# A change to a kernel

A Trainium2 kernel in raw Bass. Each change is traced through the code before it is run; then its result is given, and at the end why.

## The inputs

The reference program's inputs, by name, type and shape:

~~~text
L0_attn_x: float32 [4, 512, 256]
L0_attn_Wq: float32 [256, 256]
L0_attn_bq: float32 [256]
L0_attn_Wk: float32 [256, 256]
L0_attn_bk: float32 [256]
L0_attn_Wv: float32 [256, 256]
L0_attn_bv: float32 [256]
L0_attn_Wo: float32 [256, 256]
L0_attn_bo: float32 [256]
L0_ffn_Wc: float32 [512, 256]
L0_ffn_temperature: float32 []
L0_ffn_genes: float32 [512, 32]
L0_ffn_Wd: float32 [256, 32]
L0_ffn_Wu: float32 [256, 32]
L0_ffn_norm_w: float32 [256]
L0_ffn_scale: float32 []
L1_attn_w_qkv: float32 [768, 256]
L1_attn_w_swiglu: float32 [2048, 256]
L1_attn_w_out: float32 [256, 1024]
L1_ffn_gate_w: float32 [16, 256]
L1_ffn_w_gate_up: float32 [16, 256, 352]
L1_ffn_w_down: float32 [16, 176, 256]
L1_ffn_shared_gate_up: float32 [256, 704]
L1_ffn_shared_down: float32 [352, 256]
~~~

## The kernel

This version passes the check below. Parts that the changes do not touch are left out, as marked.

~~~python
from contextlib import ExitStack
import numpy as np
import concourse.bass as bass
from concourse import mybir
F32 = mybir.dt.float32
F32R = mybir.dt.float32r
U32 = mybir.dt.uint32
ALU = mybir.AluOpType
ACT = mybir.ActivationFunctionType
AX = mybir.AxisListType.X
P = 128
NB = 4
T = 512
D = 256
NT = T // P
E = 16
EPS = 2.0 ** -23
LN_EPS = 1e-5
LOWEST = -3.4e38
TILES = 47
TW = 48
EW = 2 * 352 + 2 * D
V_BQ, V_BK, V_BV, V_BO, V_NW, V_SC, V_TP = 0, 2, 4, 6, 8, 10, 11
C_LN, C_LNR, C_RMS = 0, 1, 2
C_ID, C_MEAN, C_TRI, C_IOTA, C_TOK, CW = 8, 136, 264, 392, 520, 536
class Queue:
    def __init__(self, name, sem, clock):
        self.name, self.sem, self.clock = name, sem, clock
        self.n, self.ops, self.seen, self.time = 0, [], {}, 0.0
        self.table, self.tick, self.warm, self.slow, self.matmul = None, (0, 0), False, None, None
    def wait(self, *tokens):
        for t in tokens:
            if t is None:
                continue
            self.time = max(self.time, self.clock.get((id(t[0]), t[1]), 0.0))
            sem, value = t
            if self.seen.get(id(sem), 0) < value:
                self.seen[id(sem)] = value
                self.ops.append(lambda e, s=sem, v=value: e.wait_ge(s, v))
    def table_for(self, f):
        for needs, name in (((ACT.Ln,), "natural_log_exp_and_others"), ((ACT.Silu,), "silu_and_others"), ((ACT.Tanh,), "exp_and_others"),
                            ((ACT.Exp,), "natural_log_exp_and_others")):
            if f in needs and self.table not in {ACT.Ln: ("natural_log_exp_and_others",), ACT.Silu: ("silu_and_others",),
                                                 ACT.Tanh: ("exp_and_others", "silu_and_others"),
                                                 ACT.Exp: ("exp_and_others", "natural_log_exp_and_others")}[f]:
                self.ops.append(lambda e: e.preload_act_table_set(name))
                self.table = name
                self.time += 1.28
                return
# ... lines 50 to 70 left out
    def met(self, token, late=0.0):
        t = self.time + late + 0.1
        self.clock[id(token[0]), token[1]] = t
        self.clock["latest"] = max(self.clock["latest"], t)
        return token
    def do(self, waits, fn, *args, **named):
        if self.name == "act":
            self.table_for(args[2])
        self.wait(*waits)
        self.n += 1
        self.spend(fn, args, named)
        self.ops.append(lambda e: fn(*args, **named).then_inc(self.sem, 1))
        return self.met((self.sem, self.n))
    def run(self, waits, fn, *args, **named):
        if self.name == "act":
            self.table_for(args[2])
        self.wait(*waits)
        self.spend(fn, args, named)
        self.ops.append(lambda e: fn(*args, **named))
    def dma(self, waits, out, in_, sem, count):
        self.wait(*waits)
        self.ops.append(lambda e: e.dma_start(out, in_).then_inc(sem, 16))
        return self.met((sem, 16 * count), 2.5)
    def now(self):
        return (self.sem, self.n)
    def play(self, e):
        for op in self.ops:
            op(e)
BLOCKED = "blocked"
class Place:
    def __init__(self, t, r=None, sem=None):
        self.t, self.r, self.sem, self.turns, self.free, self.held = t, r, sem, 0, [], False
    def done(self, *tokens):
        assert self.held
        self.free, self.held = list(tokens), False
class Ring:
    def __init__(self, places):
        self.order = list(places)
    def take(self):
        for i, p in enumerate(self.order):
            if not p.held:
                self.order.append(self.order.pop(i))
                p.held = True
                return p
        return None
def take(*rings):
    while True:
        for r in rings:
            p = r.take()
            if p:
                return p
        yield BLOCKED
class Streams:
    def __init__(self, clock, pe):
        self.clock, self.pe, self.all = clock, pe, []
    def add(self, gen, bias=0.0, time=None, filler=False, parent=None):
        s = {"gen": gen, "time": self.clock["latest"] if time is None else time, "bias": bias, "parent": parent,
             "children": 0, "blocked": False, "filler": filler}
        self.all.append(s)
        return s
    def key(self, s):
        return (max(s["time"], self.pe.time) if s["filler"] else s["time"]) + s["bias"]
    def step(self):
        ready = [s for s in self.all if not s["children"] and not s["blocked"]]
        assert ready, "every stream stands by"
        s = min(ready, key=self.key)
        self.clock["latest"] = s["time"]
        y = next(s["gen"], "end")
        s["time"] = self.clock["latest"]
        if y == BLOCKED:
            s["blocked"] = True
        else:
            for o in self.all:
                if o["blocked"]:
                    o["blocked"] = False
                    o["time"] = max(o["time"], s["time"] - 2)
        if y == "end":
            self.all.remove(s)
            p = s["parent"]
            if p:
                p["children"] -= 1
                p["time"] = max(p["time"], s["time"])
        elif isinstance(y, list):
            s["children"] = len(y)
            for g in y:
                self.add(g, s["bias"], s["time"], s["filler"], s)
    def run(self, *until):
        while any(s in self.all for s in until):
            self.step()
def build(nc, x, vec, cst, wqkv0, wo0, wc, genes, wdu, wqkv1, wsg, wout, gate, sgu, sdn, gu, dn, part_d, out):
    with ExitStack() as ctx:
        base = nc.sbuf_base + (-nc.sbuf_base) % 32
        arena = ctx.enter_context(nc.sbuf_tensor("arena", [P, 53180], F32))
        at = [0]
        def put(name, words, dt=F32, parts=P):
            t = nc.alloc_sbuf_tensor_at(name, [parts, words], dt, offset=base + 4 * at[0])
            at[0] += words + (-words) % 8
            assert at[0] <= 53180, at
            return t
        def sem(name):
            return ctx.enter_context(nc.semaphore(name))
        clock = {"latest": 0.0}
        pe, act, dve, pool, sp = (Queue(n, sem(f"s_{n}"), clock) for n in ("pe", "act", "dve", "pool", "sp"))
        V, A, G, M = nc.vector, nc.scalar, nc.gpsimd, nc.tensor
        pe.matmul, dve.slow = M.matmul, V.reciprocal
        bank_ring = Ring([Place(ctx.enter_context(nc.psum_tensor(f"bank{i}", [P, 512], F32))) for i in range(8)])
        def bank():
            return take(bank_ring)
        W = {}
        def weight(name, ap, words, parts=P):
            W[name] = (put("w_" + name, words, parts=parts), sem("d_" + name), ap)
        def slot(name):
            o = at[0]
            f = put(name, 1024)
            r = nc.alloc_sbuf_tensor_at(name + "r", [P, 1024], F32R, offset=base + 4 * o)
            return Place(f[:, :].rearrange("p (c t) -> p c t", c=2), r[:, :].rearrange("p (c t) -> p c t", c=2))
        for name, ap, words in (("wqkv0", wqkv0, 1536), ("wc", wc, 1024), ("wo0", wo0, 512), ("genes", genes, 384)):
            weight(name, ap, words)
        weight("wdu", wdu, 512, 96)
        wdu_r = put("wdu_r", 512, F32R, 96)
        weight("wqkv1", wqkv1, 1536)
        front_slots = Ring([slot(f"sf{i}") for i in range(8)])
        route_slots = Ring(front_slots.order[5:])
        assert at[0] <= 12 * EW
        at[0] = 12 * EW
        late_slots = Ring([slot(f"sl{i}") for i in range(4)])
        at[0] = E * EW
        mw = nc.alloc_sbuf_tensor_at("mw", [P, E * EW], F32, offset=base)
        s_mw = [sem(f"d_mw{i}") for i in range(8)]
        slots = Ring([slot(f"sg{i}") for i in range(4)])
        h_slots = Ring([slot(f"sh{i}") for i in range(4)])
        weight("cst", cst, CW)
        weight("vec", vec, 12)
        weight("gate", gate, 2 * E)
        pairs = {n: (put(n + "_h", k, F32R), put(n + "_l", k, F32R)) for n, k in (("wsg", 4096), ("wout", 2048), ("sgu", 1408), ("sdn", 768))}
        res = put("rows", 16 * D)
        rows_ = res[:, :].rearrange("p (i d) -> p i d", d=D)
        misc = put("misc", 64)
        m8s = [put(f"m8{i}", 32) for i in range(2)]
        nbs = [put(f"nb{i}", 8) for i in range(2)]
        g_m = put("g_m", 4)
        g_s = put("g_s", 64)
        g_8 = put("g_8", 32)
        g_i = put("g_i", 32, U32)
        g_f = put("g_f", 8)
        hot = put("hot", 2 * 256)
        gval = put("gval", 32)
        slot_i = put("slot_i", 32, U32)
        slot_q = put("slot_q", 64, U32)
        slot_f = put("slot_f", 64)
        tab = put("tab", TW, U32)
        eoff = put("eoff", TW, U32)
        e_n = put("e_n", 96)
        e_u = put("e_u", 32, U32)
        def cells(name, n, words, parts=P):
            return Ring([Place(put(f"{name}{i}", words, parts=parts)) for i in range(n)])
        def dma_cells(name, n, words):
            r = cells(name, n, words)
            for i, p in enumerate(r.order):
                p.sem = sem(f"d_{name}{i}")
            return r
        xg = dma_cells("xg", 3, D)
        m_xt = cells("m_xt", 2, D)
        m_h = cells("m_h", 3, 176)
        m_ht = cells("m_ht", 2, D, 88)
        m_y = dma_cells("m_y", 2, D)
        s_x = [sem(f"d_x{i}") for i in range(NB)]
        s_xn = [sem(f"d_xn{i}") for i in range(NB)]
        s_st = [sem(f"d_st{i}") for i in range(9)]
        s_out = [sem(f"d_out{i}") for i in range(NB)]
        s_part = sem("d_part")
        s_ga = [sem(f"d_ga{i}") for i in range(32)]
        xn_d = nc.dram_tensor("xn_rows", (NB * T, D), F32).ap()
        y_d = nc.dram_tensor("y_rows", (TILES * P, D), F32).ap()
        c_t = W["cst"][0]
        ident = c_t[:, C_ID:C_ID + P]
        mean = c_t[:, C_MEAN:C_MEAN + P]
        tri = c_t[:, C_TRI:C_TRI + P]
        iota = c_t[:, C_IOTA:C_IOTA + P]
        tokid = c_t[:, C_TOK:C_TOK + 16]
        def w(name, inner=None):
            t = W[name][0][:, :]
            return t if inner is None else t.rearrange("p (c n) -> p c n", n=inner)
        def pair(name, inner):
            return [t[:, :].rearrange("p (c n) -> p c n", n=inner) for t in pairs[name]]
        def arrived(name):
            return (W[name][1], 16)
        def col(i):
            return w("vec")[:, i:i + 1]
        def con(i):
            return c_t[:, i:i + 1]
        def load(name):
            t, s, ap = W[name]
            sp.dma([], t[:, :], ap, s, 1)
        def product(out_, terms, *waits):
            pe.wait(*waits)
            for i, (a, b) in enumerate(terms):
                first, last = i == 0, i == len(terms) - 1
                if last:
                    return pe.do([], M.matmul, out_, a, b, start=first, stop=last)
                pe.run([], M.matmul, out_, a, b, start=first, stop=last)
        def three(ah, al, bh, bl):
            return [(ah, bh), (al, bh), (ah, bl)]
        def wide(ap):
            return ap[:, None, :].broadcast_to([P, 2, T])
        def split(src, t, *rings):
            h = yield from take(*rings)
            l = yield from take(*rings)
            for c in range(2):
                t1 = act.do([t, *h.free], A.activation, h.r[:, c, :], src[:, c, :], ACT.Copy)
                yield
                t2 = pool.do([t1, *l.free], G.tensor_tensor, l.r[:, c, :], src[:, c, :], h.r[:, c, :].bitcast(F32), ALU.subtract)
                yield
            return h, l, t2
        def chain(*gens):
            for g in gens:
                yield from g
        FR = [front_slots, late_slots, slots, h_slots]
        def norm(src, t_src, fold):
            m = yield from bank()
            sq = yield from take(*FR)
            if fold:
                t = pool.do([*t_src, *sq.free], G.tensor_tensor, sq.t[:, 0, :], src[:, 0, :], src[:, 1, :], ALU.add)
                yield
                t = product(m.t[:, :], [(mean, sq.t[:, 0, :])], t, *m.free)
                yield
            else:
                t = product(m.t[:, :], [(mean, src[:, c, :]) for c in range(2)], *t_src, *m.free)
                yield
            xc = yield from take(*FR)
            t_xc = dve.do([t, *xc.free], V.tensor_tensor, xc.t, src, wide(m.t[:, :]), ALU.subtract)
            yield
            m.done(t_xc)
            yield
            t = act.do([t_xc, t, *sq.free], A.activation, sq.t, xc.t, ACT.Square)
            yield
            v = yield from bank()
            if fold:
                t = pool.do([t], G.tensor_tensor, sq.t[:, 0, :], sq.t[:, 0, :], sq.t[:, 1, :], ALU.add)
                yield
                t = product(v.t[:, :], [(mean, sq.t[:, 0, :])], t, *v.free)
                yield
            else:
                t = product(v.t[:, :], [(mean, sq.t[:, c, :]) for c in range(2)], t, *v.free)
                yield
            sq.done(t)
            yield
            r = yield from take(*FR)
            act.do([t, *r.free], A.activation, r.t[:, 0, :], v.t[:, :], ACT.Ln, bias=con(C_LN))
            yield
            t = act.do([], A.activation, r.t[:, 1, :], v.t[:, :], ACT.Ln, bias=con(C_LNR), scale=1.0 + EPS)
            yield
            v.done(t)
            t_r = act.do([t], A.activation, r.t, r.t, ACT.Exp, scale=-0.5)
            yield
            return xc, t_xc, r, t_r
        def scan(dst, src, init, *waits):
            for c in range(2):
                t = dve.do(waits, V.tensor_tensor_scan, dst[:, c, :], src[:, c, :], src[:, c, :], init, ALU.add, ALU.bypass)
            return t
        xsl, xtok = {}, {}
        def fetch(b):
            s = yield from take(*FR)
            xsl[b] = s
            xtok[b] = sp.dma(s.free, s.t, x[b], s_x[b], 1)
            yield
        em_free, top_last, scaled = [None, None], [None, None], [None, None]
        t_mgate = [None]
        state = {}
        def front(b, fold=True):
            yield from fetch(b)
            src, t_src = xsl[b], xtok[b]
            m8, nb = m8s[b % 2], nbs[b % 2]
            xc, t_xc, r, t_r = yield from norm(src.t, [t_src, arrived("cst")], fold)
            xn = yield from take(*FR)
            xnn = yield from take(*FR)
            t_xn = dve.do([t_r, *xn.free], V.tensor_tensor, xn.t, xc.t, wide(r.t[:, 0, :]), ALU.mult)
            yield
            for c in range(2):
                t_xnn = dve.do([arrived("vec"), *xnn.free], V.scalar_tensor_tensor, xnn.t[:, c, :], xc.t[:, c, :], col(V_NW + c), r.t[:, 1, :], ALU.mult, ALU.mult)
                yield
            xc.done(t_xnn)
            r.done(t_xnn)
            yield
            ets = [(yield from take(*FR)), (yield from take(*FR))]
            last, t_q = {}, [None]
            def top(i):
                b_ = yield from bank()
                t = product(b_.t[:, :], [(xnn.t[:, c, i * P:(i + 1) * P], w("wc", 512)[:, c, :]) for c in range(2)], arrived("wc"), t_xnn, *b_.free)
                yield
                wk = yield from take(*FR)
                wt, em = wk.t[:, 0, :], wk.t[:, 1, :]
                t = dve.do([t, top_last[b % 2]], V.max, m8[:, 0:8], b_.t[:, :])
                yield
                t1 = dve.do([t, t_it, em_free[b % 2]], V.tensor_scalar, nb[:, 0:1], m8[:, 0:1], nit, None, ALU.mult)
                yield
                t = dve.do([*wk.free], V.match_replace, wt, m8[:, 0:8], b_.t[:, :], LOWEST)
                yield
                t_e = act.do([t1, t], A.activation, em, b_.t[:, :], ACT.Exp, bias=nb[:, 0:1], scale=it)
                yield
                em_free[b % 2] = t_e
                b_.done(t_e)
                yield
                for k in range(1, 4):
                    t = dve.do([t], V.max, m8[:, 8 * k:8 * k + 8], wt)
                    yield
                    t = dve.do([t], V.match_replace, wt, m8[:, 8 * k:8 * k + 8], wt, LOWEST)
                    yield
                t = dve.do([t, t_e], V.scalar_tensor_tensor, em, wt, LOWEST / 1.1, em, ALU.is_le, ALU.mult, accum_out=nb[:, 1:2])
                yield
                top_last[b % 2] = t
                t = dve.do([t, scaled[b % 2]], V.reciprocal, nb[:, 2:3], nb[:, 1:2])
                yield
                t = pool.do([t], G.tensor_scalar, em, em, nb[:, 2:3], 1.0, ALU.mult, ALU.mult)
                yield
                scaled[b % 2] = t
                yield
                b_ = yield from bank()
                pe.wait(t, *b_.free)
                for g in range(4):
                    t = pe.do([], M.transpose, b_.t[:, g * P:(g + 1) * P], em[:, g * P:(g + 1) * P], ident)
                wk.done(t)
                for h in range(2):
                    last["et"] = act.do([t, *ets[h].free], A.activation, ets[h].t[:, :, i * P:(i + 1) * P],
                                        b_.t[:, h * 2 * P:(h + 1) * 2 * P].rearrange("p (g t) -> p g t", g=2), ACT.Copy)
                    yield
                b_.done(last["et"])
                yield
            def project(j):
                b_ = yield from bank()
                t = product(b_.t[:, :], [(w("wqkv0", 768)[:, c, j * P:(j + 1) * P], xn.t[:, c, :]) for c in range(2)],
                            arrived("wqkv0"), t_xn, *b_.free)
                return b_, t
            def phi(j0, bias):
                ph = yield from take(*FR)
                rl = yield from take(*FR)
                for j in range(2):
                    b_, t = yield from project(j0 + j)
                    t_q[0] = t
                    act.do([t, arrived("vec"), *ph.free], A.activation, ph.t[:, j, :], b_.t[:, :], ACT.Exp, bias=col(bias + j))
                    yield
                    t = act.do([*rl.free], A.activation, rl.t[:, j, :], b_.t[:, :], ACT.Relu, bias=col(bias + j))
                    yield
                    b_.done(t)
# ... lines 415 to 419 left out
            def attend():
                phk, t_phk = yield from phi(2, V_BK)
                pv = yield from take(*FR)
                for j in range(2):
                    b_, t = yield from project(4 + j)
                    t_pv = dve.do([t, t_phk, *pv.free], V.scalar_tensor_tensor, pv.t[:, j, :], b_.t[:, :], col(V_BV + j), phk.t[:, j, :], ALU.add, ALU.mult)
                    yield
                    b_.done(t_pv)
                    yield
                phk.done(t_pv)
                kv = yield from take(*FR)
                t_kv = scan(kv.t, pv.t, 0.0, t_pv, *kv.free)
                pv.done(t_kv)
                phq, t_phq = yield from phi(0, V_BQ)
                xn.done(t_q[0])
                t = dve.do([t_phq, t_kv], V.scalar_tensor_tensor, kv.t, phq.t, 0.25, kv.t, ALU.mult, ALU.mult)
                yield
                phq.done(t)
                last["ctx"] = (kv, t)
                yield
            def tops():
                for i in range(NT):
                    yield from top(i)
            yield [attend(), tops()]
            kv, t_ctx = last["ctx"]
            t_et = last["et"]
            b_ = yield from bank()
            t = product(b_.t[0:96, :], [(w("genes", 96)[:, g, :], ets[g // 2].t[:, g % 2, :]) for g in range(4)], arrived("genes"), t_et, *b_.free)
            yield
            for s in ets:
                s.done(t)
            x_ = yield from take(*FR)
            xr_ = x_.r[0:96, 0, :]
            t = act.do([t, *x_.free], A.activation, xr_, b_.t[0:96, :], ACT.Copy)
            yield
            t_ex = dve.do([t], V.tensor_tensor, x_.r[64:96, 0, :], b_.t[64:96, :], x_.r[64:96, 0, :].bitcast(F32), ALU.subtract)
            yield
            b_.done(t_ex)
            yield
            th = yield from take(*FR)
            up = yield from take(*FR)
            for j in range(2):
                d_ = yield from bank()
                u_ = yield from bank()
                t = product(d_.t[:, :], [(wdu_r[:, j * P:(j + 1) * P], xr_)], t_wdu[0], t_ex, *d_.free)
                yield
                t_t = act.do([t, *th.free], A.activation, th.t[:, j, :], d_.t[:, :], ACT.Tanh)
                yield
                d_.done(t_t)
                t = product(u_.t[:, :], [(wdu_r[:, D + j * P:D + (j + 1) * P], xr_)], *u_.free)
                yield
                t_up = dve.do([t, t_t, *up.free], V.scalar_tensor_tensor, up.t[:, j, :], u_.t[:, :], col(V_SC), th.t[:, j, :], ALU.mult, ALU.mult)
                yield
                u_.done(t_up)
                yield
            x_.done(t)
            th.done(t_up)
            t_up = pool.do([t_up], G.tensor_tensor, up.t, up.t, xnn.t, ALU.mult)
            yield
            xnn.done(t_up)
            x1 = yield from take(*FR)
            t_up = pool.do([t_up], G.tensor_tensor, up.t, up.t, src.t, ALU.add)
            yield
            src.done(t_up)
            for j in range(2):
                b_ = yield from bank()
                t = product(b_.t[:, :], [(w("wo0", D)[:, c, j * P:(j + 1) * P], kv.t[:, c, :]) for c in range(2)], arrived("wo0"), t_ctx, *b_.free)
                yield
                t_x1 = dve.do([t, t_up, *x1.free], V.scalar_tensor_tensor, x1.t[:, j, :], b_.t[:, :], col(V_BO + j), up.t[:, j, :], ALU.add, ALU.add)
                yield
                b_.done(t_x1)
            kv.done(t)
            up.done(t_x1)
            yield
            xc, t_xc, r, t_r = yield from norm(x1.t, [t_x1], fold)
            xn2 = yield from take(*FR)
            xr = yield from take(*FR)
            t_xr = dve.do([t_r, *xr.free], V.tensor_tensor, xr.t, xc.t, wide(r.t[:, 1, :]), ALU.mult)
            yield
            t_xn2 = dve.do([*xn2.free], V.tensor_tensor, xn2.t, xc.t, wide(r.t[:, 0, :]), ALU.mult)
            yield
            xc.done(t_xn2)
            r.done(t_xn2)
            t_s = pool.do([t_xn2], G.tensor_tensor, x1.t, x1.t, xn2.t, ALU.add)
            yield
            yield
            raw = []
            for j in range(2):
                b_ = yield from bank()
                t = product(b_.t[:, :], [(w("wqkv1", 768)[:, c, j * P:(j + 1) * P], xr.t[:, c, :]) for c in range(2)], arrived("wqkv1"), t_xr, *b_.free)
                yield
                raw.append((b_, t))
            yield
            homes = [(late_slots, slots), (slots, late_slots)][b % 2][:1 + (b < 2)]
            def turned():
                t_w = []
                for srct, t0, dst in ((xn2, t_xn2, None), (x1, t_s, rows_)):
                    o = (yield from take(*FR)) if dst is None else None
                    for h in range(2):
                        b_ = yield from bank()
                        pe.wait(t0, *b_.free)
                        for n in range(4):
                            i, c = 2 * h + n // 2, n % 2
                            t = pe.do([], M.transpose, b_.t[:, n * P:(n + 1) * P], srct.t[:, c, i * P:(i + 1) * P], ident)
                        if o:
                            t1 = act.do([t, *o.free], A.activation, o.t[:, h, :], b_.t[:, :], ACT.Copy)
                            yield
                        else:
                            t1 = act.do([t], A.activation, dst[:, 4 * b + 2 * h:4 * b + 2 * h + 2, :], b_.t[:, :].rearrange("p (i d) -> p i d", d=D), ACT.Copy)
                            yield
                        b_.done(t1)
                        yield
                    last["turned"] = last.get("turned") or t
                    if o:
                        t2 = sp.dma([t1], xn_d[b * T:(b + 1) * T, :].rearrange("(i p) d -> p i d", p=P), o.t.rearrange("p h (i d) -> p (h i) d", d=D), s_xn[b], 1)
                        o.done(t2)
                        t_w.append(t2)
                    else:
                        x1.done(t)
                        state["rows", b] = t1
                state["xn", b] = t_w[0]
            def gates():
                while b and ("hot", b - 1) not in state:
                    yield BLOCKED
                t_before = state.get(("hot", b - 1))
                b_ = yield from bank()
                pe.wait(arrived("gate"), t_xn2, *b_.free)
                for i in range(NT):
                    t = product(b_.t[:, i * E:(i + 1) * E], [(xn2.t[:, c, i * P:(i + 1) * P], w("gate", E)[:, c, :]) for c in range(2)])
                    yield
                last["gate"] = t
                def v3(tt, n=E):
                    return tt.rearrange("p (i e) -> p i e", e=n)
                gl, gs, g8 = v3(b_.t[:, 0:NT * E]), v3(g_s[:, :]), v3(g_8[:, :], 8)
                gm = g_m[:, 0:4, None].broadcast_to([P, NT, E])
                t = dve.do([t, t_before], V.tensor_reduce, g_m[:, 0:4], gl, AX, ALU.max)
                yield
                t = dve.do([t], V.tensor_tensor, gs, gl, gm, ALU.subtract)
                yield
                b_.done(t)
                t = act.do([t], A.activation, gs, gs, ACT.Exp)
                yield
                yield
                t = dve.do([t], V.tensor_reduce, g_m[:, 0:4], gs, AX, ALU.add)
                yield
                t = dve.do([t], V.reciprocal, g_m[:, 0:4], g_m[:, 0:4])
                yield
                t = dve.do([t], V.tensor_tensor, gs, gs, gm, ALU.mult)
                yield
                for i in range(NT):
                    t1 = dve.do([t], V.max, g8[:, i, :], gs[:, i, :])
                    yield
                for i in range(NT):
                    t = dve.do([t1], V.max_index, v3(g_i[:, :], 8)[:, i, :], g8[:, i, :], gs[:, i, :])
                    yield
                gv = v3(gval[:, :], 2)[:, 4 * b:4 * b + 4, :]
                dve.do([], V.tensor_copy, gv, g8[:, :, 0:2])
                yield
                t = dve.do([t], V.tensor_copy, v3(g_f[:, :], 2), v3(g_i[:, :], 8)[:, :, 0:2])
                yield
                for k in range(2):
                    ho = v3(hot[:, k * 256 + 64 * b:k * 256 + 64 * b + 64])
                    t1 = dve.do([t], V.tensor_tensor, ho, iota[:, None, 0:E].broadcast_to([P, NT, E]),
                                v3(g_f[:, :], 2)[:, :, k:k + 1].broadcast_to([P, NT, E]), ALU.is_equal)
                    yield
                state["hot", b] = t1
                yield
            t_y2 = {}
            def ykv():
                hat = []
                for n in range(2):
# ... lines 591 to 622 left out
                    sq.done(t1)
                    t1 = act.do([t1], A.activation, h.t, h.t, ACT.Exp, scale=(-1.0, 1.0)[n])
                    yield
                    hat.append((h, t1))
                    yield
                (eq, t_eq), (wk, t_wk) = hat
                wv = yield from take(*FR)
                for j in range(2):
                    b_ = yield from bank()
                    t = product(b_.t[:, :], [(w("wqkv1", 768)[:, c, (4 + j) * P:(5 + j) * P], xr.t[:, c, :]) for c in range(2)], *b_.free)
                    yield
                    t_wv = dve.do([t, t_wk, *wv.free], V.tensor_tensor, wv.t[:, j, :], b_.t[:, :], wk.t[:, j, :], ALU.mult)
                    yield
                    b_.done(t_wv)
                    yield
                xr.done(t)
                kc = yield from take(*FR)
                wc_ = yield from take(*FR)
                t_kc = scan(kc.t, wv.t, 0.0, t_wv, *kc.free)
                t_wc = scan(wc_.t, wk.t, 1e-6, *wc_.free)
                wv.done(t_kc)
                wk.done(t_wc)
                yield
                t = dve.do([t_eq, t_wc], V.scalar_tensor_tensor, eq.t, eq.t, 1.0, wc_.t, ALU.add, ALU.mult)
                yield
                for c in range(2):
                    t = dve.do([t], V.reciprocal, eq.t[:, c, :], eq.t[:, c, :])
                    yield
                    t_y = dve.do([t], V.tensor_tensor, kc.t[:, c, :], kc.t[:, c, :], eq.t[:, c, :], ALU.mult)
                    yield
                    yield
                wc_.done(t_y)
                eq.done(t_y)
                yh, yl, t = yield from split(kc.t, t_y, *homes)
                kc.done(t)
                state["y", b] = (yh, yl, t)
                yield
            def x2():
                xh, xl, t = yield from split(xn2.t, t_xn2, *homes)
                last["x2"] = t
                state["x2", b] = (xh, xl, t)
            yield [ykv(), chain(gates(), turned(), x2())]
            xn2.done(last["x2"], last["gate"], last["turned"])
        HS = {}
        RT = (route_slots,)
        def dense(b, direct, parts=(0, 1)):
            yh, yl, t_y = state["y", b]
            xh, xl, t_x = state["x2", b]
            if 0 in parts:
                state["acc", b] = [(yield from bank()), (yield from bank())]
                for a in state["acc", b]:
                    pe.wait(*a.free)
            acc = state["acc", b]
            H = (h_slots,)
            def chunk(k):
                if k < 8:
                    wn, on, inner, m, n, go, uo, sh, sl, t_s = "wsg", "wout", 2048, P, k, 1024, 0, yh, yl, t_y
                else:
                    wn, on, inner, n, go, uo, sh, sl, t_s = "sgu", "sdn", 704, k - 8, 0, 352, xh, xl, t_x
                    m = min(P, 352 - n * P)
                wh, wl = pair(wn, inner)
# ... lines 684 to 686 left out
                def gather(o):
                    b_ = yield from bank()
                    terms = []
                    for c in range(2):
                        a, al = (z[:, c, o + n * P:o + n * P + m] for z in (wh, wl))
                        terms += three(a, al, sh.r[:, c, :], sl.r[:, c, :])
                    pe.wait(prepared[wn], t_s, *b_.free)
                    for n_, (p, q) in enumerate(terms):
                        t = pe.do([], M.matmul, b_.t[0:m, :], p, q, start=(n_ == 0), stop=(n_ == 5))
                        if n_ % 2:
                            yield
                    return b_, t
# ... lines 699 to 719 left out
                def down():
                    pe.wait(t2, prepared[on])
                    for i in range(NT):
                        yield
                        a = acc[i // 2].t[:, (i % 2) * D:(i % 2 + 1) * D]
                        h0, h1 = (r_.r[0:m, z, i * P:(i + 1) * P] for z in range(2))
                        for z, (p, q) in enumerate(((h0, oh), (h0, ol), (h1, oh))):
                            f = k == 0 and i % 2 == 0 and z == 0
                            t = pe.do([], M.matmul, a, p, q[0:m, n, :], start=f, stop=False, skip_group_check=True)
                    r_.done(t)
                    HS["t"] = t
# ... lines 731 to 737 left out
            if 0 in parts:
                yh.done(t)
                yl.done(t)
            if 1 in parts:
                for k in range(8, 11):
                    late.append((yield from chunk(k)))
                    t = HS["gu"]
                    yield from late.pop(0)
                xh.done(t)
                xl.done(t)
                yield from late.pop(0)
                t0 = HS["t"]
# ... lines 750 to 752 left out
                    yield
                    acc[i].done(t)
                state["rows", b] = t
                state["dense", b] = True
                yield
        def route():
            t_hot = [state["hot", b] for b in range(NB)]
            s0 = yield from take(*RT)
            s1 = yield from take(*RT)
            s2 = yield from take(*RT)
            hk = [hot[:, k * 256:(k + 1) * 256] for k in range(2)]
            mm = s0.t[:, 0, 0:256]
            t = dve.do([*t_hot, *s0.free], V.tensor_tensor, mm, hk[0], hk[1], ALU.add)
            yield
            b_ = yield from bank()
            product(b_.t[:, 0:256], [(tri, mm)], t, *b_.free)
            t = product(b_.t[:, 256:512], [(mean, mm)])
            yield
            def ei(ap):
                return ap.rearrange("p (i e) -> p e i", e=E)
            cnt, inc, bas, pos = s0.t[:, 0, 256:512], s0.t[:, 1, 0:256], s0.t[:, 1, 256:512], s1.t[:, 0, 0:256]
            part = s1.t[:, 0, 256:512]
            t_part = sp.dma(s1.free, part, part_d, s_part, 1)
            def g3(ap):
                return ap.rearrange("p (e i) -> p e i", e=E)
            t = dve.do([t], V.tensor_scalar, g3(cnt), ei(b_.t[:, 256:512]), float(D), None, ALU.mult)
            yield
            t = dve.do([t, t_part], V.tensor_tensor_scan, inc, part, cnt, 0.0, ALU.mult, ALU.add)
            yield
            last = g3(inc)[:, :, E - 1]
            t = dve.do([t], V.tensor_scalar, e_u[:, 0:16], last, 127.0, None, ALU.add)
            yield
            t = dve.do([t], V.tensor_scalar, e_u[:, 16:32], e_u[:, 0:16], 7, None, ALU.logical_shift_right)
            yield
            t = dve.do([t], V.tensor_copy, e_n[:, 0:16], e_u[:, 16:32])
            yield
            t = dve.do([t], V.tensor_tensor_scan, e_n[:, 16:32], e_n[:, 0:16], e_n[:, 0:16], 0.0, ALU.add, ALU.bypass)
            yield
            t_e = t
# ... lines 792 to 857 left out
        def load_experts(a, z, *waits):
            for n in range(a, z):
                s = s_mw[n // 2]
                o = n * EW
                sp.dma(waits, mw[:, o:o + 704], gu[n], s, 2 * (n % 2) + 1)
                state["mw"] = sp.dma([], mw[0:88, o + 704:o + EW], dn[n], s, 2 * (n % 2) + 2)
        y_tok = []
        def moe():
            tiles = [dict() for _ in range(TILES)]
            pe.wait(state["eoff"])
            def fetch_x(j):
                p = yield from take(xg)
                p.turns += 1
                pool.wait(state["tab"], *[state["xn", b] for b in range(NB)], *p.free)
                pool.ops.append(lambda e, p=p, j=j: e.indirect_dma_start(
                    out=p.t[:, :], out_offset=None, in_=xn_d, in_offset=bass.IndirectOffsetOnAxis(ap=tab[:, j:j + 1], axis=0)).then_inc(p.sem, 16))
                tiles[j]["xg"] = (p, (p.sem, 16 * p.turns))
            def turn_x(j):
                p, t = tiles[j]["xg"]
                b_ = yield from bank()
                pe.wait(t, *b_.free)
                for c in range(2):
                    t = pe.do([], M.transpose, b_.t[:, c * P:(c + 1) * P], p.t[:, c * P:(c + 1) * P], ident)
                p.done(t)
                q = yield from take(m_xt)
                t = act.do([t, *q.free], A.activation, q.t[:, :], b_.t[:, 0:2 * P], ACT.Copy)
                yield
                b_.done(t)
                tiles[j]["xt"] = (q, t)
            def up_(j):
# ... lines 888 to 890 left out
                def go(e):
                    r = e.value_load(eoff[0:1, j:j + 1], min_val=0, max_val=(E - 1) * EW)
                    tiles[j]["off"] = r
                    for c in range(2):
                        mm = e.matmul(b_.t[:, 0:352], q.t[:, c * P:(c + 1) * P], mw[:, bass.DynSlice(r + c * 352, 352)], start=(c == 0), stop=(c == 1))
                    mm.then_inc(pe.sem, 1)
                pe.n += 1
                pe.ops.append(go)
# ... lines 899 to 907 left out
            def turn_h(j):
                h, t = tiles[j]["h"]
                b_ = yield from bank()
                pe.wait(t, *b_.free)
                for c in range(2):
                    t = pe.do([], M.transpose, b_.t[0:88, c * P:(c + 1) * P], h.t[:, c * 88:(c + 1) * 88], ident)
                h.done(t)
                q = yield from take(m_ht)
                t = act.do([t, *q.free], A.activation, q.t[:, :], b_.t[0:88, 0:2 * P], ACT.Copy)
                yield
                b_.done(t)
                tiles[j]["ht"] = (q, t)
            def down(j):
# ... lines 921 to 923 left out
                def go(e):
                    r = tiles[j]["off"]
                    for c in range(2):
                        mm = e.matmul(b_.t[:, 0:D], q.t[:, c * P:(c + 1) * P], mw[0:88, bass.DynSlice(r + (704 + c * D), D)], start=(c == 0), stop=(c == 1))
                    mm.then_inc(pe.sem, 1)
                pe.n += 1
                pe.ops.append(go)
# ... lines 931 to 955 left out
        def experts_here(k):
            return [(s, 64) for s in s_mw] if k == 0 else []
        def combine(b):
            got = []
            for i in range(4 * b, 4 * b + 4):
                for k in range(2):
# ... lines 962 to 965 left out
                    o = p.t[:, (n % 4) // 2, (n % 2) * D:(n % 2 + 1) * D]
                    pool.wait(state["slot"], *y_tok, *p.free)
                    s = s_ga[8 * b + n]
                    pool.ops.append(lambda e, o=o, i=i, k=k, s=s: e.indirect_dma_start(
# ... lines 970 to 986 left out
        prepared, t_wdu = {}, [None]
        def prep():
            n = 0
            for name, ap, words in (("wsg", wsg, 4096), ("wout", wout, 2048), ("sgu", sgu, 1408), ("sdn", sdn, 768)):
# ... lines 991 to 1003 left out
                prepared[name] = t
            state["prep"] = True
        load("cst")
        for n in ("vec", "wqkv0", "wc"):
            load(n)
        for n in ("wo0", "genes", "wdu", "wqkv1", "gate"):
            load(n)
        t = dve.do([arrived("vec")], V.tensor_scalar, misc[:, 0:1], col(V_TP), 0.1, None, ALU.max)
        t = dve.do([t], V.reciprocal, misc[:, 1:2], misc[:, 0:1])
        t_it = dve.do([t], V.tensor_scalar, misc[:, 2:3], misc[:, 1:2], -1.0, None, ALU.mult)
        it, nit = misc[:, 1:2], misc[:, 2:3]
        def prep_wdu():
            t = pool.do([arrived("wdu")], G.tensor_copy, wdu_r[:, :], w("wdu"))
            yield
            t_wdu[0] = dve.do([t], V.tensor_tensor, wdu_r[32:64, :], w("wdu")[32:64, :], wdu_r[32:64, :].bitcast(F32), ALU.subtract)
            yield
            yield
        streams = Streams(clock, pe)
        def after(key, gen):
            while key not in state:
                yield BLOCKED
            yield from gen
        def closing():
            load_experts(0, 9, pe.now(), act.now(), dve.now(), pool.now(), *[state["xn", b] for b in range(NB)])
            yield
        FR.remove(h_slots)
        def place():
            return sum(not p.held for r in FR for p in r.order)
        f = [streams.add(front(0, False)), streams.add(chain(prep_wdu(), front(1, False)), 0.0, 5.0)]
        streams.add(prep(), 10.0, 5.0)
        for b in range(2, NB):
            while place() < 8 or f[b - 2] in streams.all:
                streams.step()
            if b == 2:
                d = [streams.add(chain(*[after("prep", after(("y", i), after(("x2", i), dense(i, False)))) for i in range(3)]), 0.0, None, True)]
            f.append(streams.add(front(b, False)))
        streams.run(f[2], f[3])
        print("FRONTS", clock["latest"], pe.time, act.time, dve.time, pool.time)
        for _ in closing():
            pass
        streams.add(route(), -10)
        streams.run(*d)
        load_experts(12, E, pe.now(), act.now(), dve.now(), pool.now())
        m = streams.add(moe())
        streams.run(m)
        print("MOE", clock["latest"], pe.time, act.time, dve.time, pool.time)
        d = streams.add(dense(3, True))
        c = [streams.add(chain(*[combine(b) for b in range(NB)]))]
        streams.run(d, *c)
        print("END", clock["latest"], pe.time, act.time, dve.time, pool.time)
        sp.wait(*[state["out", b] for b in range(NB)])
        block = ctx.enter_context(nc.Block())
        @block.sync
        def _(e):
            sp.play(e)
        @block.tensor
        def _(e):
            pe.play(e)
        @block.scalar
        def _(e):
            act.play(e)
        @block.vector
        def _(e):
            dve.play(e)
        @block.gpsimd
        def _(e):
            pool.play(e)
def rows(a, n=P):
    return a.reshape(-1, n, a.shape[-1]).transpose(1, 0, 2).reshape(n, -1)
def kernel(**inputs):
# ... lines 1074 to 1078 left out
    def cols(v):
        return v.reshape(-1, P).T
# ... lines 1081 to 1116 left out
    for k, v in arrays.items():
        v = _np.ascontiguousarray(v)
        sent["in_" + k] = v
        aps[k] = nc.dram_tensor("in_" + k, v.shape, _mybir.dt.from_np(v.dtype), kind="ExternalInput").ap()
    aps["out"] = nc.dram_tensor("out_0", (NB, T, D), _mybir.dt.float32, kind="ExternalOutput").ap()
# ... lines 1122 to 1125 left out
~~~

## The check

Each version is built for the chip and then run in the instruction-level simulator with its race detector on. The run must end, and the outputs must be finite and agree with the reference within bounds. A version can fail by a data race, a semaphore race, a deadlock, NaN or inf, wrong values, a read of memory that it has not written, or a refusal by the build. The simulator fills memory that was never written with NaN and refuses most reads of bytes that still belong to an earlier tile.

## Change 1, to the kernel above

~~~diff
--- before.py
+++ after.py
@@ -131,6 +131,7 @@
     def key(self, s):
         return (max(s["time"], self.pe.time) if s["filler"] else s["time"]) + s["bias"]
     def step(self):
+        print("X", self.clock["latest"]) if 0 else None
         ready = [s for s in self.all if not s["children"] and not s["blocked"]]
         assert ready, "every stream stands by"
         s = min(ready, key=self.key)
@@ -199,6 +200,8 @@
         s_mw = [sem(f"d_mw{i}") for i in range(8)]
         slots = Ring([slot(f"sg{i}") for i in range(4)])
         h_slots = Ring([slot(f"sh{i}") for i in range(4)])
+        cells_at = at[0]
+        cell_slots = Ring([slot(f"sc{i}") for i in range(3)])
         weight("cst", cst, CW)
         weight("vec", vec, 12)
         weight("gate", gate, 2 * E)
@@ -216,11 +219,8 @@
         hot = put("hot", 2 * 256)
         gval = put("gval", 32)
         slot_i = put("slot_i", 32, U32)
-        slot_q = put("slot_q", 64, U32)
-        slot_f = put("slot_f", 64)
         tab = put("tab", TW, U32)
         eoff = put("eoff", TW, U32)
-        e_n = put("e_n", 96)
         e_u = put("e_u", 32, U32)
         def cells(name, n, words, parts=P):
             return Ring([Place(put(f"{name}{i}", words, parts=parts)) for i in range(n)])
@@ -229,11 +229,17 @@
             for i, p in enumerate(r.order):
                 p.sem = sem(f"d_{name}{i}")
             return r
+        end, at[0] = at[0], cells_at
         xg = dma_cells("xg", 3, D)
         m_xt = cells("m_xt", 2, D)
         m_h = cells("m_h", 3, 176)
         m_ht = cells("m_ht", 2, D, 88)
         m_y = dma_cells("m_y", 2, D)
+        slot_q = put("slot_q", 64, U32)
+        slot_f = put("slot_f", 64)
+        e_n = put("e_n", 96)
+        assert at[0] <= cells_at + 3072
+        at[0] = end
         s_x = [sem(f"d_x{i}") for i in range(NB)]
         s_xn = [sem(f"d_xn{i}") for i in range(NB)]
         s_st = [sem(f"d_st{i}") for i in range(9)]
@@ -282,10 +288,18 @@
                 t2 = pool.do([t1, *l.free], G.tensor_tensor, l.r[:, c, :], src[:, c, :], h.r[:, c, :].bitcast(F32), ALU.subtract)
                 yield
             return h, l, t2
+        def split_here(p, *t):
+            h = yield from take(*FR)
+            for c in range(2):
+                t1 = act.do([*t, *h.free], A.activation, h.r[:, c, :], p.t[:, c, :], ACT.Copy)
+                yield
+                t2 = pool.do([t1], G.tensor_tensor, p.r[:, c, :], p.t[:, c, :], h.r[:, c, :].bitcast(F32), ALU.subtract)
+                yield
+            return h, p, t2
         def chain(*gens):
             for g in gens:
                 yield from g
-        FR = [front_slots, late_slots, slots, h_slots]
+        FR = [front_slots, late_slots, slots, cell_slots]
         def norm(src, t_src, fold):
             m = yield from bank()
             sq = yield from take(*FR)
@@ -344,15 +358,16 @@
             xc, t_xc, r, t_r = yield from norm(src.t, [t_src, arrived("cst")], fold)
             xn = yield from take(*FR)
             xnn = yield from take(*FR)
-            t_xn = dve.do([t_r, *xn.free], V.tensor_tensor, xn.t, xc.t, wide(r.t[:, 0, :]), ALU.mult)
+            t_xn = pool.do([t_r, *xn.free], G.tensor_tensor, xn.t, xc.t, wide(r.t[:, 0, :]), ALU.mult)
             yield
             for c in range(2):
                 t_xnn = dve.do([arrived("vec"), *xnn.free], V.scalar_tensor_tensor, xnn.t[:, c, :], xc.t[:, c, :], col(V_NW + c), r.t[:, 1, :], ALU.mult, ALU.mult)
                 yield
-            xc.done(t_xnn)
-            r.done(t_xnn)
-            yield
-            ets = [(yield from take(*FR)), (yield from take(*FR))]
+            xc.done(t_xnn, t_xn)
+            r.done(t_xnn, t_xn)
+            yield
+            x_ = yield from take(*FR)
+            xr_ = x_.r[0:96, 0, :]
             last, t_q = {}, [None]
             def top(i):
                 b_ = yield from bank()
@@ -389,12 +404,18 @@
                 pe.wait(t, *b_.free)
                 for g in range(4):
                     t = pe.do([], M.transpose, b_.t[:, g * P:(g + 1) * P], em[:, g * P:(g + 1) * P], ident)
+                t = act.do([t], A.activation, wt, b_.t[:, :], ACT.Copy)
+                b_.done(t)
+                yield
+                b_ = yield from bank()
+                t = product(b_.t[0:96, 0:P], [(w("genes", 96)[:, g, :], wt[:, g * P:(g + 1) * P]) for g in range(4)], arrived("genes"), t, *b_.free)
                 wk.done(t)
-                for h in range(2):
-                    last["et"] = act.do([t, *ets[h].free], A.activation, ets[h].t[:, :, i * P:(i + 1) * P],
-                                        b_.t[:, h * 2 * P:(h + 1) * 2 * P].rearrange("p (g t) -> p g t", g=2), ACT.Copy)
-                    yield
-                b_.done(last["et"])
+                yield
+                t = act.do([t, *x_.free], A.activation, x_.r[0:96, 0, i * P:(i + 1) * P], b_.t[0:96, 0:P], ACT.Copy)
+                yield
+                o = x_.r[64:96, 0, i * P:(i + 1) * P]
+                last["ex"] = dve.do([t], V.tensor_tensor, o, b_.t[64:96, 0:P], o.bitcast(F32), ALU.subtract)
+                b_.done(last["ex"])
                 yield
             def project(j):
                 b_ = yield from bank()
@@ -442,20 +463,7 @@
                     yield from top(i)
             yield [attend(), tops()]
             kv, t_ctx = last["ctx"]
-            t_et = last["et"]
-            b_ = yield from bank()
-            t = product(b_.t[0:96, :], [(w("genes", 96)[:, g, :], ets[g // 2].t[:, g % 2, :]) for g in range(4)], arrived("genes"), t_et, *b_.free)
-            yield
-            for s in ets:
-                s.done(t)
-            x_ = yield from take(*FR)
-            xr_ = x_.r[0:96, 0, :]
-            t = act.do([t, *x_.free], A.activation, xr_, b_.t[0:96, :], ACT.Copy)
-            yield
-            t_ex = dve.do([t], V.tensor_tensor, x_.r[64:96, 0, :], b_.t[64:96, :], x_.r[64:96, 0, :].bitcast(F32), ALU.subtract)
-            yield
-            b_.done(t_ex)
-            yield
+            t_ex = last["ex"]
             th = yield from take(*FR)
             up = yield from take(*FR)
             for j in range(2):
@@ -496,10 +504,10 @@
             xr = yield from take(*FR)
             t_xr = dve.do([t_r, *xr.free], V.tensor_tensor, xr.t, xc.t, wide(r.t[:, 1, :]), ALU.mult)
             yield
-            t_xn2 = dve.do([*xn2.free], V.tensor_tensor, xn2.t, xc.t, wide(r.t[:, 0, :]), ALU.mult)
-            yield
-            xc.done(t_xn2)
-            r.done(t_xn2)
+            t_xn2 = pool.do([t_r, *xn2.free], G.tensor_tensor, xn2.t, xc.t, wide(r.t[:, 0, :]), ALU.mult)
+            yield
+            xc.done(t_xr, t_xn2)
+            r.done(t_xr, t_xn2)
             t_s = pool.do([t_xn2], G.tensor_tensor, x1.t, x1.t, xn2.t, ALU.add)
             yield
             yield
@@ -645,29 +653,44 @@
                 yield
                 t = dve.do([t_eq, t_wc], V.scalar_tensor_tensor, eq.t, eq.t, 1.0, wc_.t, ALU.add, ALU.mult)
                 yield
-                for c in range(2):
-                    t = dve.do([t], V.reciprocal, eq.t[:, c, :], eq.t[:, c, :])
-                    yield
-                    t_y = dve.do([t], V.tensor_tensor, kc.t[:, c, :], kc.t[:, c, :], eq.t[:, c, :], ALU.mult)
-                    yield
-                    yield
+                t = act.do([t], A.activation, eq.t, eq.t, ACT.Ln)
+                yield
+                t = act.do([t], A.activation, eq.t, eq.t, ACT.Exp, scale=-1.0)
+                yield
+                t_y = dve.do([t], V.tensor_tensor, kc.t, kc.t, eq.t, ALU.mult)
+                yield
                 wc_.done(t_y)
                 eq.done(t_y)
-                yh, yl, t = yield from split(kc.t, t_y, *homes)
-                kc.done(t)
-                state["y", b] = (yh, yl, t)
+                if b < 2:
+                    state["y", b] = (kc, t_y)
+                else:
+                    yh, yl, t = yield from split(kc.t, t_y, *homes)
+                    kc.done(t)
+                    state["y", b] = (yh, yl, t)
                 yield
             def x2():
-                xh, xl, t = yield from split(xn2.t, t_xn2, *homes)
-                last["x2"] = t
-                state["x2", b] = (xh, xl, t)
+                if b < 2:
+                    state["x2", b] = (xn2, t_xn2)
+                else:
+                    xh, xl, t = yield from split(xn2.t, t_xn2, *homes)
+                    last["x2"] = t
+                    state["x2", b] = (xh, xl, t)
+                yield
             yield [ykv(), chain(gates(), turned(), x2())]
-            xn2.done(last["x2"], last["gate"], last["turned"])
+            if b < 2:
+                state["x2", b] += (last["gate"], last["turned"])
+                state["front", b] = True
+            else:
+                xn2.done(last["x2"], last["gate"], last["turned"])
         HS = {}
         RT = (route_slots,)
         def dense(b, direct, parts=(0, 1)):
-            yh, yl, t_y = state["y", b]
-            xh, xl, t_x = state["x2", b]
+            if b < 2:
+                yh, yl, t_y = yield from split_here(*state["y", b])
+                xh, xl, t_x = yield from split_here(*state["x2", b])
+            else:
+                yh, yl, t_y = state["y", b]
+                xh, xl, t_x = state["x2", b]
             if 0 in parts:
                 state["acc", b] = [(yield from bank()), (yield from bank())]
                 for a in state["acc", b]:
@@ -762,7 +785,7 @@
             s2 = yield from take(*RT)
             hk = [hot[:, k * 256:(k + 1) * 256] for k in range(2)]
             mm = s0.t[:, 0, 0:256]
-            t = dve.do([*t_hot, *s0.free], V.tensor_tensor, mm, hk[0], hk[1], ALU.add)
+            t = dve.do([*t_hot, *state["closed"], *s0.free], V.tensor_tensor, mm, hk[0], hk[1], ALU.add)
             yield
             b_ = yield from bank()
             product(b_.t[:, 0:256], [(tri, mm)], t, *b_.free)
@@ -1024,9 +1047,12 @@
                 yield BLOCKED
             yield from gen
         def closing():
+            state["closed"] = [pe.now(), act.now(), dve.now(), pool.now()]
+            for ring in (xg, m_xt, m_h, m_ht, m_y):
+                for p in ring.order:
+                    p.free = [pe.now(), act.now(), dve.now(), pool.now()]
             load_experts(0, 9, pe.now(), act.now(), dve.now(), pool.now(), *[state["xn", b] for b in range(NB)])
             yield
-        FR.remove(h_slots)
         def place():
             return sum(not p.held for r in FR for p in r.order)
         f = [streams.add(front(0, False)), streams.add(chain(prep_wdu(), front(1, False)), 0.0, 5.0)]
@@ -1035,7 +1061,7 @@
             while place() < 8 or f[b - 2] in streams.all:
                 streams.step()
             if b == 2:
-                d = [streams.add(chain(*[after("prep", after(("y", i), after(("x2", i), dense(i, False)))) for i in range(3)]), 0.0, None, True)]
+                d = [streams.add(chain(*[after("prep", after(("y", i), after(("x2", i), after(("front", i), dense(i, False)) if i < 2 else dense(i, False)))) for i in range(3)]), 0.0, None, True)]
             f.append(streams.add(front(b, False)))
         streams.run(f[2], f[3])
         print("FRONTS", clock["latest"], pe.time, act.time, dve.time, pool.time)
~~~

### Trace

1. Hunks in order.
   - `step`: a print that never fires.
   - Arena: three slots `sc0..2` are added as `cell_slots`. The cells `xg`, `m_xt`, `m_h`, `m_ht`, `m_y` and `slot_q`, `slot_f`, `e_n` are laid over them.
   - `split_here`: a split whose low half overwrites its source. `FR` gains `cell_slots` in place of `h_slots`.
   - `front`: `t_xn` goes from DVE to Pool, and `ets` gives way to one early `x_`.
   - `top`: the genes product runs per 128 tokens through `wt`.
   - `t_xn2` goes to Pool.
   - `ykv`: the reciprocal becomes Ln and Exp on ACT. For b < 2 the splits move into `dense`.
   - `route` waits on `state["closed"]`. `closing` sets the cells' `free`. `d` also waits for `("front", i)`.

2. Space in words. `E * EW` = 16 × 1216 = 19456. Eight slots make 27648. cst, vec and gate (536 + 16 + 32) make 28232. The pairs (2 × 8320) make 44872. `rows` makes 48968. From misc to `e_u` without the moved names, the total reaches 49960. The old tail was 2832 + 224 = 3056, giving 53016. The new one adds 3072, giving 53032, under the 53180 of the assert. Inside the overlay, 768 + 512 + 528 + 512 + 512 + 64 + 64 + 96 = 3056 ≤ 3072. Space closes.

3. `t_xn` on Pool: `pool.do([t_r, *xn.free], G.tensor_tensor, xn.t, xc.t, wide(r.t[:, 0, :]), ALU.mult)`. All operands are in SBUF, so Pool may take them. `t_r` is the ACT Exp over all of `r.t`; it follows the Ln, which waited for the variance product, which waited for the Square, which waited for `t_xc`. Both sources are therefore ready. `project` waits on `t_xn`, now a Pool token. This instruction closes.

4. What did the old `t_xn` do for its neighbour? The next DVE instruction is `dve.do([arrived("vec"), *xnn.free], V.scalar_tensor_tensor, xnn.t[:, c, :], xc.t[:, c, :], col(V_NW + c), r.t[:, 1, :], ...)`. It reads `r.t[:, 1, :]`, which ACT writes twice: by `ACT.Ln` with `C_LNR`, then by the in-place Exp of `t_r`. Its own list does not hold `t_r`. Previously the DVE queue waited for `t_r` one instruction earlier, in `t_xn`. That wait has gone to the Pool queue with the instruction.

5. Can another wait stand in for it? In `Queue.wait` only the listed tokens become `wait_ge`. `arrived("vec")` was already waited for by the DVE's first `misc` instruction, so it adds nothing. `xnn.free` is empty for a fresh slot. For a reused one it holds the tokens of the last user: front 0 has freed only `sq`, with a PE token of the variance product, and that product precedes both Ln instructions. It cannot order the Exp.

6. Could a DVE instruction of another stream, placed in between, wait on a later ACT token? On front 0's first trip the DVE queue holds the three `misc` instructions and then `t_xc`, which waits for the mean product on PE. Front 1 begins at time 5.0 with `prep_wdu`, whose DVE instruction waits on a Pool token, and its own `t_xc` waits on PE. None of these printed waits names an ACT token as late as front 0's `t_r`. The lines of `prep` are partly left out, so a chance wait there cannot be excluded, but no printed line supplies the order.

7. Run by hand for front 0. DVE finishes `t_xc` and then meets `t_xnn` for c = 0 with its wait list satisfied. Meanwhile ACT must do Square, PE must do two matmuls, and ACT must do two Ln and one Exp. DVE reads `r.t[:, 1, :]` while ACT has yet to write it. The Trainium skill's overview says engines run in parallel unless a semaphore stands between them, and that unsynchronised access to the same memory is a hazard. This is a DVE read against an ACT write with nothing ordering them. The same read also loses its wait for `xc`: DVE wrote `xc.t` in `t_xc`, and the Vector engine page warns that the DRAIN does not make a same-engine read after write safe.

8. `t_xn2`: `t_xr` stays on DVE with `t_r` in its list, and the Pool instruction names `t_r` and `xn2.free`. The slots are released with `xc.done(t_xr, t_xn2)`, covering both readers. This closes.

9. `top`: ACT copies the transposes to `wt` after the PE token. PE had waited for the Pool scaling, behind the reciprocal and the `is_le` instruction that last read `wt`. The genes product waits for the copy. `x_.r[0:96, 0, ...]` is written by ACT after `x_.free`, and DVE subtracts in place on 64:96 after `t`. The bank is freed by `last["ex"]`. PE waits for `t_ex`, the last of four DVE tokens, before the `wdu_r` product. This closes.

10. `split_here`: ACT waits for all of `*t`. For `xn2` these are `t_xn2`, `last["gate"]` and `last["turned"]`. Pool overwrites `p.r` only after `t1`, so the PE readers have finished; the Pool reader `t_s` has too, since PE waited for `t_s` before the `x1` transposes and ACT waited for those transposes in `turned`, ahead of `t1`. `("front", i)` is set before `dense(i)` starts. In `ykv` the Ln and Exp chain by tokens, and `t_y` waits for the Exp. The DVE queue has already waited for `t_wc`, which is later than `t_kc`. These close.

11. `closing` runs when fronts 2 and 3 end. `dense(1)` may then still hold `kc`, `xn2` or their high halves anywhere in `FR`, in `sf0..4` under experts 0 to 8 or in `sc0..2` under the cells. The older `homes` kept them in `late_slots` and `slots`. `load_experts(0, 9, ...)` waits only for instructions issued so far. Whether `dense(1)` has ended by then depends on `spend` and on `chunk`, both partly left out, so this is a possible second race.

12. Weighing. The moved wait of step 4 is met in front 0, early, on the plain path, and no printed line restores it; step 11 depends on the schedule. The unordered DVE read against the ACT write of `r.t[:, 1, :]` should be reported by the race detector. Since the slot may still be unwritten, a refused read of unwritten memory is the other face of the same fault. Nothing printed suggests a build refusal first. The forecast is a data race.

Verdict before the run: it fails with a data race (chance of passing: 4 in 100).

### Result

The version failed with a data race.

~~~text
RaceCondition: Single-core race (core 0)
READ(sf4_64) without proper synchronization with prior op WRITE(sf4_64) which is DVE instruction #5, but this READ is only synchronized with DVE instructions through #2.
Prior Instruction I-5138 : DVE TensorTensor wait:S[s_pe]>=1 out=[dt.float32@sf4_64_set:[[1024, 128], [1, 1024]]] in=[dt.float32@sf0_56_set:[[1024, 128], [1, 1024]], dt.float32@bank0_set:[[512, 128], [0, 2], [1, 512]]] op=AluOpType.subtract  update:S[s_dve]++1
Current Instruction I-5141 : DVE TensorScalarPtr out=[dt.float32@sl0_72_set:[[1024, 128], [1, 512]]] in=[dt.float32@sf4_64_set:[[1024, 128], [1, 512]], dt.float32@w_vec_104_set+8:[[12, 128], [1, 1]], dt.float32@sf6_68_set+512:[[1024, 128], [1, 512]]] op0=AluOpType.mult reverse0=False op1=AluOpType.mult reverse1=False apply_transpose=False is_tensor_scalar_addr=False is_scalar_tensor_tensor=True is_tensor_tensor_scan=False negate_second_output=False  update:S[s_dve]++1
~~~

## Trying a fix

Steps 4 and 7 found it: `t_xnn` (I-5141) reads `sf4_64`, the `xc.t` of DVE #5, synchronized only through #2, and `sf6_68` unordered too. It must list `t_r`. Step 11's reuse before `dense(1)` ends and `closed`, lacking the `xn` DMA tokens, are the same slip.

~~~diff
--- before.py
+++ after.py
@@ -362,5 +362,5 @@
             yield
             for c in range(2):
-                t_xnn = dve.do([arrived("vec"), *xnn.free], V.scalar_tensor_tensor, xnn.t[:, c, :], xc.t[:, c, :], col(V_NW + c), r.t[:, 1, :], ALU.mult, ALU.mult)
+                t_xnn = dve.do([t_r, arrived("vec"), *xnn.free], V.scalar_tensor_tensor, xnn.t[:, c, :], xc.t[:, c, :], col(V_NW + c), r.t[:, 1, :], ALU.mult, ALU.mult)
                 yield
             xc.done(t_xnn, t_xn)
@@ -1048,5 +1048,5 @@
             yield from gen
         def closing():
-            state["closed"] = [pe.now(), act.now(), dve.now(), pool.now()]
+            state["closed"] = [pe.now(), act.now(), dve.now(), pool.now(), *[state["xn", b] for b in range(NB)]]
             for ring in (xg, m_xt, m_h, m_ht, m_y):
                 for p in ring.order:
@@ -1065,4 +1065,6 @@
             f.append(streams.add(front(b, False)))
         streams.run(f[2], f[3])
+        while ("dense", 1) not in state:
+            streams.step()
         print("FRONTS", clock["latest"], pe.time, act.time, dve.time, pool.time)
         for _ in closing():
~~~

`t_r` follows the Square, which waited for `t_xc`, so one token orders both `xc.t` and `r.t[:, 1, :]`. Stepping until `("dense", 1)` is in `state` ends every use of the bytes of experts 0 to 8 and of the cells before they are reloaded, and `closed` now covers the row stores. The added waits move the modelled times, so slots may be taken in another order; a standstill over `homes` or a fault behind left-out lines remains possible. A pass is likelier than not. Chance of passing: 72 in 100.

The patched version passed the check.

The run confirms that `t_r` in the list of `t_xnn` cures the reported fault and keeps the move to Pool; it was not run on a chip. No run tested the other two hunks alone, so neither is proven needed. They may add order: loads held behind `dense(1)`, and `route` behind the row stores. "the same slip" is false for both: no wait moved in either, and step 11's doubt rests on left-out lines. "It must list `t_r`" is too strict: the token of `t_xn`, which itself waits for `t_r`, would order the read too.

## Why change 1 failed

`t_xnn` needs a wait that covers `r`, because another engine, ACT, writes it, and one that covers `xc`: by the Vector engine page, the DRAIN does not make a same-engine read after write safe. Before the change, `t_xn` stood just ahead on DVE and its wait on `t_r` covered both.

A chip could be harmed (not run). The read of `r.t[:, 1, :]` has nothing ordering it after ACT's writes. The `xc` read could be stale if no other DVE instruction stands between: that page measured stale reads between consecutive instructions, and one intervening DVE op removes them.

The trace in hindsight. The forecast of a data race was right. Steps 4 and 5 decided it. Step 7 put the ACT write of `r` first and added the `xc` pair as a second, and step 12 expected the detector to report the `r` pair; the message names the `xc` pair instead, from the same lost wait.

Step 6 is false in "the three `misc` instructions and then `t_xc`": the message makes `t_xc` DVE instruction #5, so one more DVE instruction stands before it, likely from `prep` or `prep_wdu`. Its doubt about a chance wait from the left-out lines of `prep` is settled: ordering reached only #2.

Step 11 rests on left-out lines of `spend` and `chunk`. The patched version steps until `dense(1)` has ended before the loads, so its pass does not tell whether that race was there. The refused read in step 12 was a guess.

To carry over. When an instruction moves to another engine's queue, list the waits it carried, and check whether the next instructions left on the old queue relied on them, including for data which that same engine wrote.
